# A change to a kernel

A Trainium2 kernel in raw Bass. Each change is traced through the code before it is run; then its result is given, and at the end why.

## The inputs

From the reference program:

~~~python
kernel_name = 'mk_gnn_preln_d2_gnn_r32_714f70'
~~~

The reference program's inputs, by name, type and shape:

~~~text
x: float32 [3125, 128]
src: int32 [53125]
dst: int32 [53125]
L0_gnn_W_in: float32 [128, 128]
L0_gnn_b_in: float32 [128]
L0_gnn_W1: float32 [128, 256]
L0_gnn_b1: float32 [256]
L0_gnn_W2: float32 [256, 128]
L0_gnn_b2: float32 [128]
L0_gnn_clearance: float32 [1]
L1_gnn_W1: float32 [128, 128]
L1_gnn_b1: float32 [128]
L1_gnn_W2: float32 [128, 128]
L1_gnn_b2: float32 [128]
~~~

## The kernel

This version passes the check below. Parts that the changes do not touch are left out, as marked.

~~~python
from contextlib import ExitStack
import concourse.bass as bass
from concourse import mybir
F32 = mybir.dt.float32
F16 = mybir.dt.float16
I32 = mybir.dt.int32
ALU = mybir.AluOpType
ACT = mybir.ActivationFunctionType
AX = mybir.AxisListType
NODES = 3125
P = 128
FULL = NODES // P
LAST = NODES - FULL * P
TILES = FULL + 1
SHORT = TILES - 1
STACK = 64
EDGES = 53125
FEAT = 128
HID = 256
STEPS = 12
DT = 0.5
EPS = 1e-5
GROUP_TILES = 4
GROUPS = [(0, 4), (4, 4), (8, 4), (12, 4), (16, 4), (21, 4), (20, 1)]
NG = len(GROUPS)
TAIL = NG - 1
SPANS = [(k0 * P, min(nt * P, NODES - k0 * P)) for k0, nt in GROUPS]
K_ORDER = [(k, g) for g, (k0, nt) in enumerate(GROUPS[:TAIL]) for k in range(k0, k0 + nt) if k != SHORT]
K_ORDER += [(SHORT, TAIL - 1), (GROUPS[TAIL][0], TAIL)]
WIN = 5
WINDOWS = NODES // WIN
WQ = 125
WCOLS = WINDOWS // WQ
WROW = TILES * WIN
SLOTS = 128
CHUNK = EDGES // WQ
BANK_WIN = 4
# ... lines 38 to 43 stand in the diff
TURNS = CHUNK // SUB
OPEN = 1
SCRATCH = TILES * FEAT + 512 + 128 + 1024 + 256 + 512
SPLIT_TOP = 14
LN_SCALE = 2.0**11
def gnn_kernel(nc, x, src, dst, W_in, b_in, W1, b1, W2, b2, clearance, G1, gb1, G2, gb2, out):
    ctx = ExitStack()
    with ctx:
        def sb(name, shape, dt):
            return ctx.enter_context(nc.sbuf_tensor(name, shape, dt))
        def sem(name):
            return ctx.enter_context(nc.semaphore(name))
# ... lines 56 to 61 stand in the diff
        adj = adj_flat[:, 0:TILES * NODES].rearrange("p (k d) -> p k d", k=TILES)
        state = sb("state", [P, TILES, FEAT], F32)
        hi = sb("hi", [P, TILES, FEAT], F16)
        lo = sb("lo", [P, TILES, FEAT], F16)
        w_in = sb("w_in", [FEAT, FEAT], F32)
        w1 = sb("w1", [FEAT, HID], F32)
        w2 = sb("w2", [FEAT, 2, FEAT], F32)
        wg = sb("wg", [FEAT, 2, FEAT], F32)
        bias = sb("bias", [P, 4, FEAT], F32)
# ... lines 71 to 77 stand in the diff
        def col(n):
            at[0] += n
# ... lines 80 to 85 stand in the diff
        unscale = col(STEPS + 1)
        now_unscale = col(1)
        next_scale = col(1)
        top = col(4)
        mean_var = col(TILES * 2)
        ln_a = col(TILES)
        ln_b = col(TILES)
        dinv_col = col(TILES)
        part_max = col(8)
        deg = col(TILES)
# ... lines 96 to 102 stand in the diff
        agg = [scratch[:, o:o + 512], scratch[:, o + 512:o + 640]]
        o += 640
        hid = [scratch[:, o:o + 1024].rearrange("p (h n) -> p h n", h=2),
# ... lines 106 to 108 left out
        act_out = scratch[:, o:o + 512]
        stats = scratch[:, o:o + TILES * 6].rearrange("p (k s) -> p k s", s=6)
        ones_row = scratch[0:1, o - 256:o - 128]
# ... lines 112 to 130 stand in the diff
        o += 2 * CHUNK
        e_sk = scratch[0:WQ, o:o + CHUNK]
        e_raw = scratch[0:WQ, o + CHUNK:o + 2 * CHUNK]
# ... lines 134 to 148 left out
        room = adj_flat[0:WQ, :].bitcast(F32)
        roomi = adj_flat[0:WQ, :].bitcast(I32)
        o = [0]
# ... lines 152 to 184 stand in the diff
        ps_hid = [ps[:, 3, :], ps[:, 4, :]]
# ... lines 186 to 203 stand in the diff
        s_deg1 = sem("degrees_with_loops")
        s_sqrt = sem("degree_roots_ready")
        s_norms = sem("degree_norms_ready")
        s_norms_out = sem("degree_norms_stored")
        s_norms_in = sem("inverse_degrees_loaded")
        s_var = sem("variances_ready")
        s_std = sem("deviations_ready")
        s_y = sem("entry_rows_ready")
# ... lines 212 to 219 stand in the diff
        s_lr = [sem(f"one_hots_ready{u}") for u in range(2)]
        s_mm = [sem(f"windows_multiplied{u}") for u in range(2)]
        s_ev = [sem(f"windows_stored{u}") for u in range(2)]
        s_last = [sem(f"last_window_{n}") for n in ("one_hots", "multiplied", "stored")]
        s_now = sem("step_scales_ready")
        s_hi = sem("hi_ready")
# ... lines 226 to 233 left out
        s_upd = sem("state_updated")
# ... lines 235 to 270 left out
        def rows(t, dram, g):
            k0, nt = GROUPS[g]
# ... lines 273 to 279 left out
        def tiles_of(t, g):
            k0, nt = GROUPS[g]
            return t[:, k0:k0 + nt, :].rearrange("p k f -> p (k f)")
        def window_layout(a):
            return a.rearrange("(g q d) -> q g d", g=WCOLS, q=WQ)
        @block.sync
# ... lines 286 to 310 stand in the diff
                sp.wait_ge(s_last[2], 1)
                sp.dma_start(e_raw.bitcast(I32), dst.rearrange("(p c) -> p c", c=CHUNK)).then_inc(g_in, 16)
                sp.dma_start(e_sk.bitcast(I32), src.rearrange("(p c) -> p c", c=CHUNK)).then_inc(g_in, 16)
                with sp.Fori(0, 5) as j:
                    with sp.Fori(0, TILES) as k:
                        sp.wait_ge(g_kept, j * TILES + k + 1 + OPEN)
                        sp.dma_start(rest_dram[bass.ds(k, 1), :, bass.ds(j * BLOCK, BLOCK)].rearrange("k p d -> p (k d)"),
                                     g_rest).then_inc(g_store, 16)
                    sp.wait_ge(g_degk, j + 1 + OPEN)
                    sp.dma_start(deg_dram[bass.ds(j * BLOCK, BLOCK)].rearrange("(a n) -> a n", a=1),
                                 g_deg).then_inc(g_degs, 16)
                sp.wait_ge(g_store, 16 * (5 * TILES + OPEN))
                sp.wait_ge(g_degs, 16 * (5 + OPEN))
                sp.dma_start(rest_dram[SHORT, STACK:P, :], rest_dram[SHORT, 0:STACK, :]).then_inc(g_pair, 16)
# ... lines 325 to 374 left out
            for g in range(NG):
                sp.wait_ge(c_use[1], g + 1)
                for sbuf, dram in rows(state, out, g):
                    sp.dma_start(dram, sbuf).then_inc(s_res, 16)
            sp.wait_ge(s_res, 16 * (NG + 1))
# ... lines 380 to 413 stand in the diff
                pool.wait_ge(s_last[2], 1)
                nc.gpsimd.iota(c625, pattern=[[1, BLOCK]], base=0, channel_multiplier=0, **big).then_inc(g_count, 1)
        @block.tensor
# ... lines 417 to 474 stand in the diff
            with pe.If(missed != 0):
                pe.wait_ge(s_last[2], 1)
                pe.wait_ge(g_conv, 1)
                def tile_sum(j, number, left):
                    first = (j * (TILES + 1) + number) * TURNS
                    pe.wait_ge(g_ready, first + 1)
                    for b, (c0, n) in enumerate(HALVES):
                        nc.tensor.matmul(ps[:, b, 0:n], g_zero, c625[:, c0:c0 + n], start=True, stop=False)
                    with pe.Fori(0, TURNS) as c:
                        pe.wait_ge(g_ready, first + c + 1)
                        for s in range(SUB):
                            for b, (c0, n) in enumerate(HALVES):
                                mm = nc.tensor.matmul(ps[:, b, 0:n], left(s), gR[:, s, c0:c0 + n],
                                                      start=False, stop=False)
                        mm.then_inc(g_done, 1)
                    for b, (c0, n) in enumerate(HALVES):
                        mm = nc.tensor.matmul(ps[:, b, 0:n], g_zero, c625[:, c0:c0 + n], start=False, stop=True)
                    mm.then_inc(g_tile, 1)
                with pe.Fori(0, 5) as j:
                    with pe.Fori(0, TILES) as k:
                        pe.wait_ge(g_kept, j * TILES + k + OPEN)
                        pe.wait_ge(g_degk, j + OPEN)
# ... lines 497 to 551 left out
            for layer in range(2):
                def product(g):
# ... lines 554 to 557 left out
                    for i in range(nt):
                        mm = nc.tensor.matmul(ps_out[g == TAIL][:, i * FEAT:(i + 1) * FEAT],
                                              agg[g == TAIL][:, i * P:(i + 1) * P], wg[:, layer, :],
                                              start=True, stop=True)
                    mm.then_inc(c_out[layer], 1)
# ... lines 563 to 569 left out
                if layer == 0:
                    pe.wait_ge(s_mx, 1)
                    nc.tensor.transpose(ps[0:1, 7, 0:P], part_max[:, 7:8], ident[:, :]).then_inc(s_mxT, 1)
# ... lines 573 to 576 left out
        def _(act):
            def split_hi(group, state_count, factor):
                act.wait_ge(s_upd, state_count)
                nc.scalar.activation(tiles_of(hi, group), tiles_of(state, group), ACT.Copy, scale=factor
# ... lines 581 to 607 stand in the diff
                ps[:, 6, 0:BANK_WIN * WROW].rearrange("p (k c) -> p k c", k=TILES)[:, :, 0:WIN],
                ACT.Copy).then_inc(s_last[2], 1)
            act.wait_ge(s_deg1, 1)
            nc.scalar.activation(root[0:WQ, :], root[0:WQ, :], ACT.Sqrt).then_inc(s_sqrt, 1)
            with act.Fori(0, STEPS) as t:
                def gelu(g):
                    n = SPANS[g][1]
                    act.wait_ge(s_out, t * NG + (g if g < TAIL else 0) + OPEN)
                    for h in range(2):
                        act.wait_ge(s_hid, t * 2 * NG + 2 * g + h + 1 + OPEN)
                        nc.scalar.activation(hid[g == TAIL][:, h, 0:n], ps_hid[h][:, 0:n], ACT.Gelu,
                                             bias=b1c[:, h:h + 1], scale=now_unscale
                                             ).then_inc(s_gelu, 1)
                def tanh(g):
                    n = GROUPS[g][1] * FEAT
                    act.wait_ge(s_bias, t * NG + g + 1)
                    act.wait_ge(s_upd, (t + 1) * NG + g)
# ... lines 625 to 644 left out
            nc.scalar.activation(ln_a[:, :], ln_b[:, :], ACT.Sqrt).then_inc(s_x2s, 1)
# ... lines 646 to 651 left out
        def _(dve):
            chain = [0]
            def link(ins):
                chain[0] += 1
                ins.then_inc(s_v, 1)
                dve.wait_ge(s_v, chain[0])
# ... lines 658 to 674 stand in the diff
                link(V.tensor_scalar(bound[:, t + 1:t + 2], bound[:, t:t + 1], decay, 1.0 / (2 * DT),
                                     ALU.mult, ALU.add))
            def power_of_two(dst_, inverse, src_):
                link(V.tensor_scalar(dst_.bitcast(I32), src_.bitcast(I32), 0x7F800000, None, ALU.bitwise_and))
                link(V.tensor_scalar(inverse.bitcast(I32), dst_.bitcast(I32), -1.0, float(254 << 23),
# ... lines 680 to 685 stand in the diff
                for g, (k0, nt) in enumerate(GROUPS):
                    ready(g)
                    for k in range(k0, k0 + nt):
                        last = V.bn_stats(stats[:, k, :], state[:, k, :])
                link(last)
                for k in range(TILES):
# ... lines 692 to 715 stand in the diff
                if k1 < k0 + nt:
                    V.scalar_tensor_tensor(out=hi[STACK:P, SHORT, :], in0=values[0:STACK, SHORT, :],
                                           scalar=factor[0:STACK, :],
                                           in1=hi[0:STACK, SHORT, :], op0=ALU.mult, op1=ALU.subtract)
                return V.scalar_tensor_tensor(out=lo[:, k0:k1, :], in0=values[:, k0:k1, :], scalar=factor,
                                              in1=hi[:, k0:k1, :], op0=ALU.mult, op1=ALU.subtract)
            def split_lo(group, hi_count, factor):
                dve.wait_ge(s_hi, hi_count)
# ... lines 724 to 796 stand in the diff
            with dve.If(missed != 0):
                dve.wait_ge(s_last[2], 1)
                dve.wait_ge(g_in, 32)
# ... lines 800 to 805 left out
                def turns(j, number, with_left):
                    first_turn = (j * (TILES + 1) + number) * TURNS
                    with dve.Fori(0, TURNS) as c:
                        dve.wait_ge(g_conv, j * per_block + number + 2)
                        dve.wait_ge(g_done, first_turn + c + OPEN)
# ... lines 811 to 818 left out
                with dve.Fori(0, 5) as j:
# ... lines 820 to 835 left out
                    for b, (c0, n_) in enumerate(HALVES):
                        last = V.tensor_copy(g_deg[:, c0:c0 + n_], ps[0:1, b, 0:n_])
                    last.then_inc(g_degk, 1)
                    V.tensor_scalar(e_dst, e_dst, -float(BLOCK), None, ALU.add).then_inc(g_conv, 1)
                dve.wait_ge(g_degl, 16)
            V.tensor_scalar(root[0:WQ, :], deg[0:WQ, :], 1.0, None, ALU.add).then_inc(s_deg1, 1)
# ... lines 842 to 844 left out
            V.reciprocal(dinv[0:WQ, :], root[0:WQ, :]).then_inc(s_norms, 1)
# ... lines 846 to 849 left out
            with dve.Fori(0, STEPS) as t:
                def means(g):
                    c0, n_ = SPANS[g]
                    dve.wait_ge(s_agg, t * NG + g + 1)
                    dve.wait_ge(s_hid, t * 2 * NG + (2 * g if g < TAIL else 0) + OPEN)
                    V.tensor_tensor(agg[g == TAIL][:, 0:n_], ps_agg[2 if g == TAIL else g % 2][:, 0:n_],
                                    row[:, c0:c0 + n_], ALU.mult).then_inc(s_aggT, 1)
                def add_bias(g):
                    nt = GROUPS[g][1]
                    dve.wait_ge(s_out, t * NG + g + 1 + OPEN)
                    p_ = ps_out[g == TAIL][:, 0:nt * FEAT].rearrange("p (k f) -> p k f", f=FEAT)
                    V.tensor_tensor(p_, p_, bias_of(1, nt), ALU.add).then_inc(s_bias, 1)
# ... lines 862 to 868 stand in the diff
                dve.wait_ge(s_hi, (t + 1) * NG)
                dve.wait_ge(s_lo, (t + 1) * NG)
                V.tensor_scalar(now_unscale, unscale[:, bass.ds(t, 1)], 1.0, None, ALU.mult)
                V.tensor_scalar(next_scale, scale[:, bass.ds(t + 1, 1)], 1.0, None, ALU.mult).then_inc(s_now, 1)
# ... lines 873 to 883 left out
                add_bias(TAIL - 1)
                update(TAIL - 1)
                for g in range(3, TAIL - 1):
# ... lines 887 to 894 stand in the diff
            V.tensor_tensor(diag, diag, ident[:, :].rearrange("p (o d) -> p o d", o=1).broadcast_to((P, TILES - 1, P)),
                            ALU.add)
            corner = aflat[0:LAST, FULL * step:FULL * step + LAST]
            V.tensor_tensor(corner, corner, ident[0:LAST, 0:LAST], ALU.add)
            corner = aflat[STACK:STACK + LAST, FULL * step:FULL * step + LAST]
            V.tensor_tensor(corner, corner, ident[STACK:STACK + LAST, STACK:STACK + LAST], ALU.add).then_inc(s_diag, 1)
            dve.wait_ge(s_upd, (STEPS + 1) * NG)
            dve.wait_ge(s_lo, (STEPS + 1) * NG)
            for g in range(NG):
                dve.wait_ge(s_xr[g], 16 * parts(g))
                k0, nt = GROUPS[g]
# ... lines 906 to 909 left out
                V.scalar_tensor_tensor(out=state[:, k0:k1, :], in0=state[:, k0:k1, :], scalar=DT,
                                       in1=xload[:, k0:k1, :], op0=ALU.mult, op1=ALU.add).then_inc(s_x2, 1)
# ... lines 912 to 935 left out
            for layer in range(2):
# ... lines 937 to 943 left out
                def rows_out(g):
# ... lines 945 to 950 left out
                    ins = V.scalar_tensor_tensor(out=a_, in0=p_, scalar=back, in1=bias_of(2 + layer, nt),
# ... lines 952 to 1009 left out
~~~

## The check

Each version is built for the chip and then run in the instruction-level simulator with its race detector on. The run must end, and the outputs must be finite and agree with the reference within bounds. A version can fail by a data race, a semaphore race, a deadlock, NaN or inf, wrong values, a read of memory that it has not written, or a refusal by the build. The simulator fills memory that was never written with NaN and refuses most reads of bytes that still belong to an earlier tile.

## Change 1, to the kernel above

~~~diff
--- before.py
+++ after.py
@@ -38,6 +38,9 @@
 BANKS = 3
 BATCH = BANKS * BANK_WIN
 BATCHES = WINDOWS // BATCH
+ENTRY_BATCHES = 32
+PACK = 4096
+LANES = 32
 BLOCK = NODES // 5
 HALVES = [(0, 313), (313, BLOCK - 313)]
 SUB = 5
@@ -56,6 +59,7 @@
         rdeg_dram = nc.dram_tensor("rdeg_scratch", (NODES,), F32).ap()
         dinv_dram = nc.dram_tensor("dinv_scratch", (NODES,), F32).ap()
         deg_dram = nc.dram_tensor("deg_scratch", (NODES,), F32).ap()
+        packed_dram = nc.dram_tensor("packed_scratch", (EDGES,), I32).ap()
         x2_dram = nc.dram_tensor("x2_scratch", (NODES, FEAT), F32).ap()
         rest_dram = nc.dram_tensor("rest_scratch", (TILES, P, NODES), F16).ap()
         adj_flat = sb("adj", [P, TILES * NODES + 1], F16)
@@ -71,7 +75,7 @@
         b1c = sb("b1c", [FEAT, 2], F32)
         ident = sb("ident", [P, P], F32)
         rest_tile = sb("rest_tile", [P, GROUP_TILES * P], F16)
-        cols = sb("cols", [128, 296], F32)
+        cols = sb("cols", [128, 300], F32)
         flag = sb("flag", [1, 1], I32)
         scratch = sb("scratch", [128, SCRATCH], F32)
         at = [0]
@@ -80,6 +84,11 @@
             return cols[:, at[0] - n:at[0]]
         decay = col(1)
         keep = col(1)
+        now_keep = col(1)
+        first_scale = col(1)
+        deg_sum = col(1)
+        ones_col = col(1)
+        total = col(1)
         bound = col(STEPS + 1)
         pow2 = col(STEPS + 1)
         scale = col(STEPS + 1)
@@ -96,7 +105,7 @@
         rdeg = col(TILES)
         root = col(TILES)
         dinv = col(TILES)
-        assert at[0] <= 296
+        assert at[0] <= 300
         row = scratch[:, 0:NODES]
         xload = scratch[:, 0:TILES * FEAT].rearrange("p (k f) -> p k f", f=FEAT)
         o = TILES * FEAT
@@ -112,19 +121,21 @@
         assert o + 512 == SCRATCH
         half = scratch[:, :].bitcast(F16)
         nl, nr = 128 * BATCH, WROW * BATCH
-        count4 = half[:, 0:128 * BANK_WIN].rearrange("p (i w) -> p i w", w=BANK_WIN)
+        count_l = half[:, 0:128 * BANK_WIN].rearrange("p (i w) -> p i w", w=BANK_WIN)
         o = 128 * BANK_WIN
+        count_r = half[:, o:o + WROW * BANK_WIN].rearrange("p (i w) -> p i w", w=BANK_WIN)
+        o += WROW * BANK_WIN
         Lb, Rb = [], []
         for _ in range(2):
             Lb.append(half[:, o:o + nl].rearrange("p (b i w) -> p b i w", b=BANKS, w=BANK_WIN))
             Rb.append(half[:, o + nl:o + nl + nr].rearrange("p (b i w) -> p b i w", b=BANKS, w=BANK_WIN))
             o += nl + nr
-        src_lo = half[:, o:o + WINDOWS]
-        key = half[:, o + 626:o + 626 + WINDOWS]
+        key_l = half[:, o:o + WINDOWS]
+        key_r = half[:, o + 626:o + 626 + WINDOWS]
         o += 1252
         assert o <= SCRATCH * 2
-        yT = [scratch[:, 768 + 512 * i:1280 + 512 * i] for i in range(2)]
-        etanh = [scratch[:, 1792 + 512 * i:2304 + 512 * i] for i in range(2)]
+        late = adj_flat[:, 0:(TILES - 1) * NODES].bitcast(F32).rearrange("p (r c) -> p r c", c=NODES)
+        yT = [late[:, 4 * i:4 * i + 4, 1302:1302 + P] for i in range(2)]
         o = 0
         e_dst = scratch[0:WQ, o:o + CHUNK]
         e_src = scratch[0:WQ, o + CHUNK:o + 2 * CHUNK]
@@ -152,33 +163,31 @@
         def place(n, like=room):
             o[0] += n
             return like[:, o[0] - n:o[0]]
-        first_i = place(1, roomi)
+        e_in_d = place(CHUNK + 1, roomi)
+        e_in_s = place(CHUNK, roomi)
+        chunk_d = place(CHUNK + 2)
         first = place(1)
         thresholds = place(WINDOWS)
-        below = place((WINDOWS + 1) // 2).bitcast(F16)[:, 0:WINDOWS]
-        ones16 = place(64).bitcast(F16)
-        wbase = place(WCOLS)
-        chunk_f = place(WCOLS)
-        chunk_i = place(WCOLS, roomi)
+        past = place(WINDOWS)
+        here = place(WINDOWS)
+        packed = place(CHUNK, roomi)
         found = place(WCOLS)
         start_f = place(WCOLS)
         start_i = place(WCOLS, roomi)
-        rows_i = place(WCOLS * CHUNK, roomi).rearrange("p (g c) -> p g c", g=WCOLS)
+        wfirst = place(WCOLS)
+        wbase = place(WCOLS)
         junk = place(WCOLS * CHUNK).rearrange("p (g c) -> p g c", g=WCOLS)
         n = WCOLS * SLOTS
-        wdst_i = place(n, roomi).rearrange("p (g e) -> p g e", g=WCOLS)
-        wsrc_i = place(n, roomi).rearrange("p (g e) -> p g e", g=WCOLS)
-        wdst = place(n).rearrange("p (g e) -> p g e", g=WCOLS)
-        rem_i = place(n, roomi)
-        quot_i = place(n, roomi)
-        rem = place(n)
-        over = place(n)
-        inside = place(n)
-        keyf = place(n)
-        hits = place(n * WIN).rearrange("p (g d e) -> p g d e", g=WCOLS, d=WIN)
-        deg_sum = place(1)
-        ones_f = place(128)
-        total = place(1)
+        wedge_i = place(n, roomi).rearrange("p (g e) -> p g e", g=WCOLS)
+        wedge = place(n).rearrange("p (g e) -> p g e", g=WCOLS)
+        tall, talli = adj_flat[:, :].bitcast(F32), adj_flat[:, :].bitcast(I32)
+        edge_i = place(WINDOWS, talli)
+        lane_i = place(WINDOWS, talli)
+        row_i = place(WINDOWS, talli)
+        ones16 = place(1, tall).bitcast(F16)
+        o[0] += o[0] % 2
+        steps16 = place((WIN + 1) * (WINDOWS + 1) // 2, tall).bitcast(F16)[:, 0:(WIN + 1) * WINDOWS].rearrange(
+            "p (d q) -> p d q", d=WIN + 1)
         assert o[0] <= TILES * NODES // 2
         ps = ctx.enter_context(nc.psum_tensor("ps", [128, 8, 512], F32))
         ps_agg = [ps[:, 0, :], ps[:, 1, :], ps[:, 2, :]]
@@ -186,18 +195,25 @@
         ps_out = [ps[:, 5, :], ps[:, 6, :]]
         s_x = [sem(f"x_loaded{g}") for g in range(NG)]
         s_w = sem("weights_loaded")
-        s_first = sem("chunk_firsts_loaded")
-        s_const = sem("constants_made")
-        s_below = sem("compares_made")
-        s_chunk = sem("chunks_counted")
-        s_chunk_i = sem("chunk_numbers_ready")
-        s_rows = [sem(f"chunk_rows_loaded{g}") for g in range(WCOLS)]
+        s_dst = sem("destinations_loaded")
+        s_src = sem("sources_loaded")
+        s_b_in = sem("entry_weights_loaded")
+        s_const = sem("search_constants_made")
+        s_ident = sem("identity_made")
+        s_counts = sem("one_hot_counts_made")
+        s_here = sem("chunk_choices_ready")
+        s_packed = sem("packed_edges_ready")
+        s_packed_out = sem("packed_edges_stored")
+        s_chunk = sem("chunk_rows_ready")
         s_start = sem("window_starts_ready")
-        s_wedges = sem("window_edges_loaded")
-        s_keys = sem("window_keys_ready")
-        s_keysT = sem("window_keys_transposed")
-        s_wd = sem("window_destinations_ready")
-        s_hits = sem("window_hits_ready")
+        s_wedges = [sem(f"window_edges_loaded{g}") for g in range(WCOLS)]
+        s_keys = sem("window_edges_based")
+        s_keysT = sem("window_edges_transposed")
+        s_edge = sem("slot_edges_ready")
+        s_bits = sem("slot_fields_ready")
+        s_steps = sem("destination_steps_ready")
+        s_counted = sem("destination_steps_summed")
+        s_ln = sem("norm_factors_ready")
         s_deg = sem("degrees_counted")
         s_degsum = sem("degrees_summed")
         s_flag = sem("flag_ready")
@@ -212,8 +228,6 @@
         s_yT = sem("entry_rows_transposed")
         s_yTc = sem("entry_columns_copied")
         s_e = sem("entry_products_ready")
-        s_eb = sem("entry_biased")
-        s_et = sem("entry_tanh_ready")
         s_v = sem("vector_chain")
         s_kc = sem("window_keys_copied")
         s_tab = sem("scale_tables_ready")
@@ -286,25 +300,23 @@
         def _(sp):
             for done in (g_store, g_degs):
                 sp.sem_inc(done, 16 * OPEN)
-            with nc.allow_non_contiguous_dma("125 single integers"):
-                sp.dma_start(first_i, dst.rearrange("(p c) -> p c", c=CHUNK)[:, 0:1]).then_inc(s_first, 16)
+            d_v = dst.rearrange("(p c) -> p c", c=CHUNK)
+            s_v_ = src.rearrange("(p c) -> p c", c=CHUNK)
+            d_next = dst[CHUNK:EDGES].rearrange("(p c) -> p c", c=CHUNK)
             sp.wait_ge(s_pad, 1)
+            sp.dma_start(e_in_d[0:112, 0:CHUNK], d_v[0:112, :]).then_inc(s_dst, 16)
+            sp.dma_start(e_in_d[112:WQ, 0:CHUNK], d_v[112:WQ, :]).then_inc(s_dst, 16)
+            with nc.allow_non_contiguous_dma("the first edge of the next row of each"):
+                sp.dma_start(e_in_d[0:WQ - 1, CHUNK:CHUNK + 1], d_next[:, 0:1]).then_inc(s_dst, 16)
+            sp.dma_start(e_in_s[0:112, :], s_v_[0:112, :]).then_inc(s_src, 16)
+            sp.dma_start(e_in_s[112:WQ, :], s_v_[112:WQ, :]).then_inc(s_src, 16)
             for g in range(NG):
                 for sbuf, dram in rows(state, x, g):
                     sp.dma_start(sbuf, dram).then_inc(s_x[g], 16)
-            sp.dma_start(w_in[:, :], W_in).then_inc(s_w, 16)
-            sp.dma_start(w1[:, :], W1).then_inc(s_w, 16)
-            sp.dma_start(w2[:, :, :], W2.rearrange("(h p) f -> p h f", p=FEAT)).then_inc(s_w, 16)
-            sp.dma_start(wg[:, 0, :], G1).then_inc(s_w, 16)
-            sp.dma_start(wg[:, 1, :], G2).then_inc(s_w, 16)
-            for i, b in enumerate((b_in, b2, gb1, gb2)):
-                sp.dma_start(bias[:, i, :], b.rearrange("(a f) -> a f", a=1).broadcast_to((P, FEAT))
-                             ).then_inc(s_w, 16)
-            with nc.allow_non_contiguous_dma("a bias of 256 as two columns"):
-                sp.dma_start(b1c[:, :], b1.rearrange("(h p) -> p h", p=FEAT)).then_inc(s_w, 16)
-            with nc.allow_non_contiguous_dma("one float on every partition"):
-                sp.dma_start(decay, clearance.rearrange("(a f) -> a f", a=1).broadcast_to((128, 1))
-                             ).then_inc(s_w, 16)
+            sp.wait_ge(s_packed, 1)
+            p_v = packed_dram.rearrange("(p c) -> p c", c=CHUNK)
+            sp.dma_start(p_v[0:112, :], packed[0:112, :]).then_inc(s_packed_out, 16)
+            sp.dma_start(p_v[112:WQ, :], packed[112:WQ, :]).then_inc(s_packed_out, 16)
             sp.wait_ge(s_flag, 1)
             missed = sp.value_load(flag[0:1, 0:1], min_val=0, max_val=1)
             with sp.If(missed != 0):
@@ -380,34 +392,35 @@
         @block.gpsimd
         def _(pool):
             big = dict(allow_small_or_imprecise_dtypes=True)
+            nc.gpsimd.memset(e_in_d[:, CHUNK:CHUNK + 1], 1 << 20)
             nc.gpsimd.memset(state[:, SHORT, :], 0.0).then_inc(s_pad, 1)
             nc.gpsimd.iota(thresholds, pattern=[[WIN, WINDOWS]], base=0, channel_multiplier=0, **big)
-            nc.gpsimd.iota(wbase, pattern=[[WQ * WIN, WCOLS]], base=0, channel_multiplier=WIN, **big)
-            nc.gpsimd.memset(ones_f, 1.0)
-            nc.gpsimd.memset(ones16, 1.0).then_inc(s_const, 1)
-            nc.gpsimd.memset(ident[:, :], 0.0).then_inc(s_const, 1)
-            pool.wait_ge(s_const, 2)
+            nc.gpsimd.iota(chunk_d[:, CHUNK + 1:CHUNK + 2], pattern=[[0, 1]], base=0, channel_multiplier=CHUNK, **big)
+            nc.gpsimd.iota(wfirst, pattern=[[WQ * WIN, WCOLS]], base=0, channel_multiplier=WIN, **big).then_inc(s_const, 1)
+            nc.gpsimd.memset(ident[:, :], 0.0).then_inc(s_ident, 1)
+            pool.wait_ge(s_ident, 1)
+            nc.gpsimd.memset(ones16, 1.0)
+            nc.gpsimd.memset(ones_col, 1.0)
+            nc.gpsimd.memset(ones_row, 1.0)
             nc.gpsimd.affine_select(out=ident[:, :], in_=ident[:, :], compare_op=ALU.not_equal, fill=1.0,
-                                    base=0, pattern=[[-1, P]], channel_multiplier=1)
-            nc.gpsimd.iota(count4, pattern=[[1, 128], [0, BANK_WIN]], base=1, channel_multiplier=0, **big
-                           ).then_inc(s_const, 1)
+                                    base=0, pattern=[[-1, P]], channel_multiplier=1).then_inc(s_ident, 1)
             nc.gpsimd.memset(lo[:, SHORT, :], 0.0)
-            nc.gpsimd.memset(dinv_col[:, SHORT:TILES], 0.0).then_inc(s_const, 1)
-            pool.wait_ge(s_chunk_i, 1)
+            nc.gpsimd.memset(dinv_col[:, SHORT:TILES], 0.0)
+            nc.gpsimd.iota(count_l, pattern=[[1, 128], [0, BANK_WIN]], base=0, channel_multiplier=0, **big)
+            nc.gpsimd.iota(count_r.rearrange("p (k d) w -> p k d w", d=WIN), pattern=[[1, TILES], [LANES, WIN], [0, BANK_WIN]],
+                           base=0, channel_multiplier=0, **big).then_inc(s_counts, 1)
+            pool.wait_ge(s_packed_out, 32)
             for g in range(WCOLS):
+                pool.wait_ge(s_start, g + 1)
                 nc.gpsimd.indirect_dma_start(
-                    rows_i[:, g, :], None, dst.rearrange("(n o) -> n o", o=1),
-                    bass.IndirectOffsetOnAxis(ap=chunk_i[:, g:g + 1], axis=0)).then_inc(s_rows[g], 16)
-            pool.wait_ge(s_start, 1)
-            for g in range(WCOLS):
-                for rows, edges in ((wdst_i, dst), (wsrc_i, src)):
-                    nc.gpsimd.indirect_dma_start(
-                        rows[:, g, :], None, edges.rearrange("(n o) -> n o", o=1),
-                        bass.IndirectOffsetOnAxis(ap=start_i[:, g:g + 1], axis=0)).then_inc(s_wedges, 16)
-            pool.wait_ge(s_wd, 1)
-            for d in range(WIN):
-                last = nc.gpsimd.tensor_scalar(hits[:, :, d, :], wdst, float(d), None, ALU.is_equal)
-            last.then_inc(s_hits, 1)
+                    wedge_i[:, g, :], None, packed_dram.rearrange("(n o) -> n o", o=1),
+                    bass.IndirectOffsetOnAxis(ap=start_i[:, g:g + 1], axis=0)).then_inc(s_wedges[g], 16)
+            pool.wait_ge(s_ln, 1)
+            for g, (k0, nt) in enumerate(GROUPS):
+                for k in range(k0, k0 + nt):
+                    last = nc.gpsimd.tensor_scalar(state[:, k, :], state[:, k, :], ln_a[:, k:k + 1], ln_b[:, k:k + 1],
+                                                   ALU.mult, ALU.add)
+                last.then_inc(s_y, 1)
             pool.wait_ge(s_flag, 1)
             missed = pool.value_load(flag[0:1, 0:1], min_val=0, max_val=1)
             with pool.If(missed != 0):
@@ -417,58 +430,66 @@
         def _(pe):
             for done in (*s_mm, g_done, s_restu, s_hid, s_out):
                 pe.sem_inc(done, OPEN)
-            pe.wait_ge(s_below, 1)
+            pe.wait_ge(s_here, 1)
             for g in range(WCOLS):
-                mm = nc.tensor.matmul(ps[0:WQ, 7, g:g + 1], below[:, g * WQ:(g + 1) * WQ], ones16[:, 0:1],
-                                      start=True, stop=True)
-            mm.then_inc(s_chunk, 1)
+                nc.tensor.matmul(ps[0:WQ, g, 0:CHUNK + 2], here[:, g * WQ:(g + 1) * WQ], chunk_d, start=True, stop=True
+                                 ).then_inc(s_chunk, 1)
+            pe.wait_ge(s_ident, 2)
+            for g in range(WCOLS):
+                pe.wait_ge(s_keys, g + 1)
+                nc.tensor.transpose(ps[:, g, 0:WQ], wedge[:, g, :], ident[0:WQ, 0:WQ]).then_inc(s_keysT, 1)
+            pe.wait_ge(s_steps, 1)
+            for g in range(WCOLS):
+                for d in range(WIN + 1):
+                    mm = nc.tensor.matmul(ps[0:WQ, 6, g * (WIN + 1) + d:g * (WIN + 1) + d + 1],
+                                          steps16[:, d, g * WQ:(g + 1) * WQ], ones16[:, 0:1], start=True, stop=True)
+            mm.then_inc(s_counted, 1)
+            pe.wait_ge(s_deg, 1)
+            nc.tensor.matmul(ps[0:1, 6, 64:65], deg_sum[0:WQ, :], ones_col[0:WQ, :], start=True, stop=True
+                             ).then_inc(s_degsum, 1)
             def entry_transpose(g):
                 k0, nt = GROUPS[g]
                 pe.wait_ge(s_y, g + 1)
-                if g >= 2:
-                    pe.wait_ge(s_yTc, g - 1)
+                if g == 0:
+                    pe.wait_ge(s_flag, 1)
+                else:
+                    pe.wait_ge(s_yTc, g)
                 for i in range(nt):
-                    mm = nc.tensor.transpose(ps[:, g % 2, i * P:(i + 1) * P], state[:, k0 + i, :], ident[:, :])
+                    mm = nc.tensor.transpose(ps[:, 6, i * P:(i + 1) * P], state[:, k0 + i, :], ident[:, :])
                 mm.then_inc(s_yT, 1)
             def entry_product(g):
                 k0, nt = GROUPS[g]
+                pe.wait_ge(s_b_in, 32)
                 pe.wait_ge(s_yTc, g + 1)
-                if g >= 2:
-                    pe.wait_ge(s_et, g - 1)
+                if g >= 1:
+                    pe.wait_ge(s_upd, g)
+                nc.tensor.matmul(ps[:, 7, 0:nt * FEAT], ones_row, bias[0:1, 0:1, :].broadcast_to((1, nt, FEAT)),
+                                 start=True, stop=False)
                 for i in range(nt):
-                    mm = nc.tensor.matmul(ps[:, 2 + g % 2, i * FEAT:(i + 1) * FEAT],
-                                          yT[g % 2][:, i * P:(i + 1) * P], w_in[:, :], start=True, stop=True)
+                    mm = nc.tensor.matmul(ps[:, 7, i * FEAT:(i + 1) * FEAT], yT[g % 2][:, i, :], w_in[:, :],
+                                          start=False, stop=(i == nt - 1))
                 mm.then_inc(s_e, 1)
-            pe.wait_ge(s_const, 4)
-            pe.wait_ge(s_w, 16 * 11)
-            entry_transpose(0)
-            for g in range(NG):
-                if g + 1 < NG:
-                    entry_transpose(g + 1)
-                entry_product(g)
-            pe.wait_ge(s_keys, 1)
-            pe.wait_ge(s_et, NG)
-            for n, t in enumerate((rem, keyf)):
-                for g in range(WCOLS):
-                    mm = nc.tensor.transpose(ps[:, 2 * n + g // 4, (g % 4) * WQ:(g % 4 + 1) * WQ],
-                                             t[:, g * SLOTS:(g + 1) * SLOTS], ident[0:WQ, 0:WQ])
-            mm.then_inc(s_keysT, 1)
-            pe.wait_ge(s_deg, 1)
-            nc.tensor.matmul(ps[0:WQ, 7, 8:9], ones_f[:, 0:WQ], deg_sum, start=True, stop=True).then_inc(s_degsum, 1)
-            pe.wait_ge(s_kc, 1)
             def window(buf, w, bank, place):
                 b, i_ = w // BANK_WIN, w % BANK_WIN
                 target = bank[:, 0:BANK_WIN * WROW].rearrange("p (k c) -> p k c", k=TILES)
                 return nc.tensor.matmul(target[:, :, place * WIN:(place + 1) * WIN], Lb[buf][:, b, :, i_],
                                         Rb[buf][:, b, :, i_].rearrange("p (k d) -> p k d", d=WIN),
                                         start=True, stop=True)
-            with pe.Fori(0, BATCHES // 2) as i:
+            def multiply(u, i):
+                pe.wait_ge(s_lr[u], i + 1)
+                pe.wait_ge(s_ev[u], i + OPEN)
+                for w in range(BATCH):
+                    mm = window(u, w, ps[:, 3 * u + w // BANK_WIN, :], w % BANK_WIN)
+                mm.then_inc(s_mm[u], 1)
+            for b in range(ENTRY_BATCHES):
+                multiply(b % 2, b // 2)
+                if b % 4 == 2 and b // 4 < NG:
+                    entry_transpose(b // 4)
+                if b % 4 == 0 and 1 <= b // 4 <= NG:
+                    entry_product(b // 4 - 1)
+            with pe.Fori(ENTRY_BATCHES // 2, BATCHES // 2) as i:
                 for u in range(2):
-                    pe.wait_ge(s_lr[u], i + 1)
-                    pe.wait_ge(s_ev[u], i + OPEN)
-                    for w in range(BATCH):
-                        mm = window(u, w, ps[:, 3 * u + w // BANK_WIN, :], w % BANK_WIN)
-                    mm.then_inc(s_mm[u], 1)
+                    multiply(u, i)
             pe.wait_ge(s_last[0], 1)
             window(0, 0, ps[:, 6, :], 0).then_inc(s_last[1], 1)
             missed = pe.value_load(flag[0:1, 0:1], min_val=0, max_val=1)
@@ -581,27 +602,61 @@
                                      ).then_inc(s_hi, 1)
             for done in (*s_ev, s_gelu, s_tanh):
                 act.sem_inc(done, OPEN)
+            with nc.allow_non_contiguous_dma("one float on every partition"):
+                act.dma_start(decay, clearance.rearrange("(a f) -> a f", a=1).broadcast_to((128, 1))).then_inc(s_w, 16)
+            act.dma_start(w_in[:, :], W_in).then_inc(s_b_in, 16)
+            act.dma_start(bias[0:1, 0, :], b_in.rearrange("(a f) -> a f", a=1)).then_inc(s_b_in, 16)
+            act.dma_start(w1[:, :], W1).then_inc(s_w, 16)
+            act.dma_start(w2[:, :, :], W2.rearrange("(h p) f -> p h f", p=FEAT)).then_inc(s_w, 16)
+            act.dma_start(wg[:, 0, :], G1).then_inc(s_w, 16)
+            act.dma_start(wg[:, 1, :], G2).then_inc(s_w, 16)
+            for i, b in enumerate((b2, gb1, gb2)):
+                act.dma_start(bias[:, i + 1, :], b.rearrange("(a f) -> a f", a=1).broadcast_to((P, FEAT))
+                              ).then_inc(s_w, 16)
+            with nc.allow_non_contiguous_dma("a bias of 256 as two columns"):
+                act.dma_start(b1c[:, :], b1.rearrange("(h p) -> p h", p=FEAT)).then_inc(s_w, 16)
+            def slot_edges(g):
+                act.wait_ge(s_keysT, g + 1)
+                nc.scalar.activation(edge_i[:, g * WQ:(g + 1) * WQ], ps[:, g, 0:WQ], ACT.Copy).then_inc(s_edge, 1)
+            def slot_keys(g):
+                act.wait_ge(s_bits, g + 1)
+                q = slice(g * WQ, (g + 1) * WQ)
+                nc.scalar.activation(key_l[:, q], row_i[:, q], ACT.Copy)
+                nc.scalar.activation(key_r[:, q], lane_i[:, q], ACT.Copy).then_inc(s_kc, 1)
+            slot_edges(0)
+            for g in range(1, WCOLS):
+                slot_edges(g)
+                slot_keys(g - 1)
+            slot_keys(WCOLS - 1)
             act.wait_ge(s_var, 1)
             nc.scalar.activation(ln_a[:, :], ln_b[:, :], ACT.Sqrt).then_inc(s_std, 1)
-            act.wait_ge(s_tab, 1)
-            for g in range(NG):
-                n = GROUPS[g][1] * FEAT
-                act.wait_ge(s_eb, g + 1)
+            def entry_copy(g):
+                nt = GROUPS[g][1]
+                act.wait_ge(s_yT, g + 1)
                 if g >= 2:
-                    act.wait_ge(s_upd, g - 1)
-                nc.scalar.activation(etanh[g % 2][:, 0:n], ps[:, 2 + g % 2, 0:n], ACT.Tanh).then_inc(s_et, 1)
-                if g >= 1:
-                    split_hi(g - 1, g, scale[:, 0:1])
-            split_hi(TAIL, NG, scale[:, 0:1])
-            with act.Fori(0, BATCHES // 2) as i:
+                    act.wait_ge(s_e, g - 1)
+                nc.scalar.activation(yT[g % 2][:, 0:nt, :], ps[:, 6, 0:nt * P].rearrange("p (k f) -> p k f", f=P),
+                                     ACT.Relu).then_inc(s_yTc, 1)
+            def entry_tanh(g):
+                act.wait_ge(s_e, g + 1)
+                nc.scalar.activation(tiles_of(state, g), ps[:, 7, 0:GROUPS[g][1] * FEAT], ACT.Tanh).then_inc(s_upd, 1)
+            def evict(u, i):
+                act.wait_ge(s_mm[u], i + 1 + OPEN)
+                nc.scalar.activation(
+                    adj[:, :, bass.ds((i * 2 + u) * BATCH * WIN, BATCH * WIN)].rearrange(
+                        "p k (b c) -> p b k c", b=BANKS),
+                    ps[:, 3 * u:3 * u + 3, 0:BANK_WIN * WROW].rearrange(
+                        "p b (k c) -> p b k c", k=TILES), ACT.Copy).then_inc(s_ev[u], 1)
+            for b in range(ENTRY_BATCHES):
+                evict(b % 2, b // 2)
+                if b % 4 == 2 and b // 4 < NG:
+                    entry_copy(b // 4)
+                if b % 4 == 0 and 1 <= b // 4 <= NG:
+                    entry_tanh(b // 4 - 1)
+                    split_hi(b // 4 - 1, b // 4, first_scale)
+            with act.Fori(ENTRY_BATCHES // 2, BATCHES // 2) as i:
                 for u in range(2):
-                    act.wait_ge(s_mm[u], i + 1 + OPEN)
-                    act.wait_ge(s_kc, 1)
-                    nc.scalar.activation(
-                        adj[:, :, bass.ds((i * 2 + u) * BATCH * WIN, BATCH * WIN)].rearrange(
-                            "p k (b c) -> p b k c", b=BANKS),
-                        ps[:, 3 * u:3 * u + 3, 0:BANK_WIN * WROW].rearrange(
-                            "p b (k c) -> p b k c", k=TILES), ACT.Copy).then_inc(s_ev[u], 1)
+                    evict(u, i)
             act.wait_ge(s_last[1], 1)
             nc.scalar.activation(
                 adj[:, :, NODES - WIN:NODES],
@@ -658,17 +713,30 @@
             V = nc.vector
             for done in (g_kept, g_degk, s_aggT):
                 dve.sem_inc(done, OPEN)
-            dve.wait_ge(s_first, 16)
-            dve.wait_ge(s_const, 3)
-            link(V.tensor_copy(first, first_i))
-            V.tensor_scalar(below, thresholds, first, None, ALU.is_gt).then_inc(s_below, 1)
-            dve.wait_ge(s_chunk, 1)
-            link(V.tensor_scalar(chunk_f, ps[0:WQ, 7, 0:WCOLS], -1.0, 0.0, ALU.add, ALU.max))
-            link(V.tensor_scalar(chunk_f, chunk_f, float(CHUNK), None, ALU.mult))
-            V.tensor_copy(chunk_i, chunk_f).then_inc(s_chunk_i, 1)
-            dve.wait_ge(s_w, 16 * 11)
+            dve.wait_ge(s_const, 1)
+            link(V.tensor_scalar(wbase, wfirst, float(PACK), None, ALU.mult))
+            dve.wait_ge(s_dst, 48)
+            link(V.tensor_copy(first, e_in_d[:, 0:1]))
+            V.memset(first[0:1, :], -1.0)
+            link(V.tensor_copy(chunk_d[:, 0:CHUNK + 1], e_in_d))
+            link(V.tensor_scalar(past, thresholds, chunk_d[:, CHUNK:CHUNK + 1], None, ALU.is_gt))
+            V.scalar_tensor_tensor(out=here, in0=thresholds, scalar=first, in1=past, op0=ALU.is_gt, op1=ALU.subtract
+                                   ).then_inc(s_here, 1)
+            dve.wait_ge(s_src, 32)
+            V.scalar_tensor_tensor(out=packed, in0=e_in_d[:, 0:CHUNK], scalar=float(PACK), in1=e_in_s, op0=ALU.mult,
+                                   op1=ALU.add).then_inc(s_packed, 1)
+            for g in range(WCOLS):
+                dve.wait_ge(s_chunk, g + 1)
+                link(V.tensor_scalar(junk[:, g, :], ps[0:WQ, g, 0:CHUNK], wfirst[:, g:g + 1], 0.0, ALU.is_lt, ALU.add,
+                                     accum_out=found[:, g:g + 1]))
+                link(V.tensor_scalar(start_f[:, g:g + 1], found[:, g:g + 1], ps[0:WQ, g, CHUNK + 1:CHUNK + 2], 0.0,
+                                     ALU.add, ALU.max))
+                V.tensor_scalar(start_i[:, g:g + 1], start_f[:, g:g + 1], float(EDGES - SLOTS), None, ALU.min
+                                ).then_inc(s_start, 1)
+            dve.wait_ge(s_w, 16 * 9)
             link(V.tensor_scalar(keep, decay, 0.0, -DT, ALU.max, ALU.mult))
             link(V.tensor_scalar(keep, keep, 1.0, None, ALU.add))
+            V.tensor_scalar(now_keep, keep, 1 / DT, None, ALU.mult)
             link(V.scalar_tensor_tensor(out=decay, in0=keep, scalar=-1.0, in1=keep, op0=ALU.mult, op1=ALU.max))
             link(V.memset(bound[:, 0:1], 2.0))
             for t in range(STEPS):
@@ -680,6 +748,7 @@
                                      ALU.mult, ALU.add))
             power_of_two(pow2, scale, bound)
             link(V.tensor_scalar(scale, scale, 2.0**SPLIT_TOP, None, ALU.mult))
+            V.tensor_scalar(first_scale, scale[:, 0:1], 1 / DT, None, ALU.mult)
             V.tensor_scalar(unscale, pow2, 2.0**-SPLIT_TOP * DT, None, ALU.mult).then_inc(s_tab, 1)
             mv = mean_var[:, :].rearrange("p (k s) -> p k s", s=2)
             def statistics(ready):
@@ -692,24 +761,35 @@
                     last = V.bn_aggr(mv[:, k, :], stats[:, k, :])
                 link(last)
                 return V.tensor_scalar(ln_b[:, :], mv[:, :, 1], EPS, None, ALU.add)
-            for g in range(WCOLS):
-                dve.wait_ge(s_rows[g], 16)
-                last = V.tensor_scalar(junk[:, g, :], rows_i[:, g, :], wbase[:, g:g + 1], 0.0, ALU.is_lt, ALU.add,
-                                       accum_out=found[:, g:g + 1])
-            link(last)
-            link(V.tensor_tensor(start_f, found, chunk_f, ALU.add))
-            link(V.tensor_scalar(start_f, start_f, float(EDGES - SLOTS), None, ALU.min))
-            V.tensor_copy(start_i, start_f).then_inc(s_start, 1)
             statistics(lambda g: dve.wait_ge(s_x[g], 16 * parts(g))).then_inc(s_var, 1)
+            def key_group(g):
+                dve.wait_ge(s_wedges[g], 16)
+                V.tensor_scalar(wedge[:, g, :], wedge_i[:, g, :], wbase[:, g:g + 1], float(LANES * 1023), ALU.subtract,
+                                ALU.min).then_inc(s_keys, 1)
+            def key_fields(g):
+                dve.wait_ge(s_edge, g + 1)
+                q = slice(g * WQ, (g + 1) * WQ)
+                V.tensor_scalar(row_i[:, q], edge_i[:, q], P - 1, None, ALU.bitwise_and)
+                V.tensor_scalar(lane_i[:, q], edge_i[:, q], 7, None, ALU.arith_shift_right).then_inc(s_bits, 1)
+            key_group(0)
+            for g in range(1, WCOLS):
+                key_group(g)
+                key_fields(g - 1)
+            key_fields(WCOLS - 1)
             dve.wait_ge(s_std, 1)
             link(V.reciprocal(ln_a[:, :], ln_a[:, :]))
-            link(V.scalar_tensor_tensor(out=ln_b[:, :], in0=mv[:, :, 0], scalar=-1.0, in1=ln_a[:, :],
-                                        op0=ALU.mult, op1=ALU.mult))
-            for g, (k0, nt) in enumerate(GROUPS):
-                for k in range(k0, k0 + nt):
-                    last = V.tensor_scalar(state[:, k, :], state[:, k, :], ln_a[:, k:k + 1], ln_b[:, k:k + 1],
-                                           ALU.mult, ALU.add)
-                last.then_inc(s_y, 1)
+            V.scalar_tensor_tensor(out=ln_b[:, :], in0=mv[:, :, 0], scalar=-1.0, in1=ln_a[:, :], op0=ALU.mult,
+                                   op1=ALU.mult).then_inc(s_ln, 1)
+            dve.wait_ge(s_kc, WCOLS)
+            for d in range(WIN + 1):
+                last = V.tensor_scalar(steps16[:, d, :], key_r, float(LANES * d), None, ALU.is_ge)
+            last.then_inc(s_steps, 1)
+            dve.wait_ge(s_counted, 1)
+            sums = ps[0:WQ, 6, 0:WCOLS * (WIN + 1)].rearrange("p (g d) -> p g d", d=WIN + 1)
+            link(V.tensor_copy(root[0:WQ, :].rearrange("p (g d) -> p g d", d=WIN), sums[:, :, 1:WIN + 1]))
+            link(V.tensor_tensor(deg[0:WQ, :].rearrange("p (g d) -> p g d", d=WIN), sums[:, :, 0:WIN],
+                                 root[0:WQ, :].rearrange("p (g d) -> p g d", d=WIN), ALU.subtract))
+            V.tensor_reduce(deg_sum[0:WQ, :], deg[0:WQ, :], AX.X, ALU.add).then_inc(s_deg, 1)
             def lo_of(group, values, factor):
                 k0, nt = GROUPS[group]
                 k1 = min(k0 + nt, FULL)
@@ -724,73 +804,30 @@
                 lo_of(group, state, factor).then_inc(s_lo, 1)
             def bias_of(row_, nt):
                 return bias[:, row_:row_ + 1, :].broadcast_to((P, nt, FEAT))
-            def entry_copy(g):
-                n = GROUPS[g][1] * P
-                dve.wait_ge(s_yT, g + 1)
-                if g >= 2:
-                    dve.wait_ge(s_e, g - 1)
-                V.tensor_scalar(yT[g % 2][:, 0:n], ps[:, g % 2, 0:n], 0.0, None, ALU.max).then_inc(s_yTc, 1)
-            def entry_bias(g):
-                nt = GROUPS[g][1]
-                dve.wait_ge(s_e, g + 1)
-                p_ = ps[:, 2 + g % 2, 0:nt * FEAT].rearrange("p (k f) -> p k f", f=FEAT)
-                V.tensor_tensor(p_, p_, bias_of(0, nt), ALU.add).then_inc(s_eb, 1)
-            def entry_state(g):
-                n = GROUPS[g][1] * FEAT
-                dve.wait_ge(s_et, g + 1)
-                V.tensor_scalar(tiles_of(state, g), etanh[g % 2][:, 0:n], 1 / DT, None, ALU.mult).then_inc(s_upd, 1)
-            entry_copy(0)
-            for g in range(NG):
-                if g + 1 < NG:
-                    entry_copy(g + 1)
-                entry_bias(g)
-                if g >= 1:
-                    entry_state(g - 1)
-                if g >= 2:
-                    split_lo(g - 2, g - 1, scale[:, 0:1])
-            entry_state(TAIL)
-            split_lo(TAIL - 1, TAIL, scale[:, 0:1])
-            split_lo(TAIL, NG, scale[:, 0:1])
-            n = WCOLS * SLOTS
-            dve.wait_ge(s_wedges, 16 * 2 * WCOLS)
-            flat = "p g e -> p (g e)"
-            base = wbase.rearrange("p (g o) -> p g o", o=1).broadcast_to((WQ, WCOLS, SLOTS))
-            V.tensor_tensor(wdst, wdst_i, base, ALU.subtract).then_inc(s_wd, 1)
-            e_ = wsrc_i.rearrange(flat)
-            V.tensor_scalar(rem_i, e_, P - 1, None, ALU.bitwise_and)
-            link(V.tensor_scalar(quot_i, e_, 7, None, ALU.logical_shift_right))
-            w_ = wdst.rearrange(flat)
-            V.tensor_scalar(rem, rem_i, 1.0, None, ALU.add)
-            V.tensor_scalar(over, w_, 0.0, None, ALU.is_ge)
-            link(V.scalar_tensor_tensor(out=keyf, in0=quot_i, scalar=float(WIN), in1=w_, op0=ALU.mult, op1=ALU.add))
-            link(V.scalar_tensor_tensor(out=inside, in0=w_, scalar=float(WIN), in1=over, op0=ALU.is_lt, op1=ALU.mult))
-            V.scalar_tensor_tensor(out=keyf, in0=keyf, scalar=1.0, in1=inside, op0=ALU.add, op1=ALU.mult
-                                   ).then_inc(s_keys, 1)
-            dve.wait_ge(s_hits, 1)
-            link(V.tensor_reduce(deg[0:WQ, :].rearrange("p (g d) -> p g d", g=WCOLS), hits, AX.X, ALU.add))
-            V.tensor_reduce(deg_sum, deg[0:WQ, :], AX.X, ALU.add).then_inc(s_deg, 1)
-            dve.wait_ge(s_degsum, 1)
-            link(V.tensor_copy(total, ps[0:WQ, 7, 8:9]))
-            V.tensor_scalar(flag[0:1, 0:1], total[0:1, :], float(EDGES), None, ALU.not_equal).then_inc(s_flag, 1)
-            dve.wait_ge(s_keysT, 1)
-            for n_, t_ in enumerate((src_lo, key)):
-                V.tensor_copy(t_[:, 0:4 * WQ], ps[:, 2 * n_, 0:4 * WQ])
-                last = V.tensor_copy(t_[:, 4 * WQ:5 * WQ], ps[:, 2 * n_ + 1, 0:WQ])
-            last.then_inc(s_kc, 1)
-            dve.wait_ge(s_kc, 1)
             def one_hots(u, first_window, nw):
                 b, w = max(nw // BANK_WIN, 1), min(nw, BANK_WIN)
-                for buf, keys in ((Lb[u], src_lo), (Rb[u], key)):
+                for buf, keys, counts in ((Lb[u], key_l, count_l), (Rb[u], key_r, count_r)):
                     m = buf.shape[2]
                     k_ = keys[:, bass.ds(first_window, nw)].rearrange("p (b o w) -> p b o w", o=1, w=w)
-                    c_ = count4[:, 0:m, 0:w].rearrange("p (o i) w -> p o i w", o=1)
+                    c_ = counts[:, :, 0:w].rearrange("p (o i) w -> p o i w", o=1)
                     last_ = V.tensor_tensor(buf[:, 0:b, :, 0:w], c_.broadcast_to((128, b, m, w)),
                                             k_.broadcast_to((128, b, m, w)), ALU.is_equal)
                 return last_
-            with dve.Fori(0, BATCHES // 2) as i:
+            def batch(u, i):
+                dve.wait_ge(s_mm[u], i + OPEN)
+                one_hots(u, (i * 2 + u) * BATCH, BATCH).then_inc(s_lr[u], 1)
+            dve.wait_ge(s_counts, 1)
+            for b in range(ENTRY_BATCHES):
+                batch(b % 2, b // 2)
+                if b == 0:
+                    dve.wait_ge(s_degsum, 1)
+                    link(V.tensor_copy(total[0:1, :], ps[0:1, 6, 64:65]))
+                    V.tensor_scalar(flag[0:1, 0:1], total[0:1, :], float(EDGES), None, ALU.not_equal).then_inc(s_flag, 1)
+                if b % 4 == 2 and 1 <= b // 4 <= NG:
+                    split_lo(b // 4 - 1, b // 4, first_scale)
+            with dve.Fori(ENTRY_BATCHES // 2, BATCHES // 2) as i:
                 for u in range(2):
-                    dve.wait_ge(s_mm[u], i + OPEN)
-                    one_hots(u, (i * 2 + u) * BATCH, BATCH).then_inc(s_lr[u], 1)
+                    batch(u, i)
             dve.wait_ge(s_mm[0], BATCHES // 2 + OPEN)
             one_hots(0, WINDOWS - 1, 1).then_inc(s_last[0], 1)
             missed = dve.value_load(flag[0:1, 0:1], min_val=0, max_val=1)
@@ -862,7 +899,7 @@
                 def update(g):
                     n_ = GROUPS[g][1] * FEAT
                     dve.wait_ge(s_tanh, t * NG + g + 1 + OPEN)
-                    V.scalar_tensor_tensor(out=tiles_of(state, g), in0=tiles_of(state, g), scalar=keep[:, :],
+                    V.scalar_tensor_tensor(out=tiles_of(state, g), in0=tiles_of(state, g), scalar=now_keep,
                                            in1=act_out[:, 0:n_], op0=ALU.mult, op1=ALU.add).then_inc(s_upd, 1)
                 def next_lo(g):
                     split_lo(g, (t + 1) * NG + g + 1, next_scale[:, :])
@@ -887,8 +924,10 @@
                     next_lo(g)
                 add_bias(TAIL)
                 update(TAIL)
-                for g in range(TAIL - 1, NG):
-                    next_lo(g)
+                next_lo(TAIL - 1)
+                dve.wait_ge(s_hi, (t + 2) * NG)
+                V.tensor_copy(now_keep, keep)
+                next_lo(TAIL)
             aflat = adj_flat
             step = NODES + P
             diag = aflat[:, 0:(TILES - 1) * step].rearrange("p (k r) -> p k r", r=step)[:, :, 0:P]
~~~

### Trace

1. The hunks in order.
 - Constants `ENTRY_BATCHES`, `PACK`, `LANES`; new `packed_dram`; `cols` grows to 300 columns with five new ones.
 - Scratch views `count_l`, `count_r`, `key_l`, `key_r`; `yT` moves into `adj_flat`, `etanh` goes.
 - The `room` layout and semaphores change.
 - SP loads all edges and stores `packed`. Pool makes constants, gathers windows and applies the norm.
 - PE selects chunk rows in banks 0-4, transposes, counts in bank 6, and runs entry work in banks 6 and 7 between window batches.
 - ACT issues the weight loads, makes keys, and does relu, tanh and evictions.
 - DVE does the search, fields, degrees and batches. `now_keep` replaces `keep` in `update`.

2. Space. The columns are 2+52+2+4+50+75+8+100 = 293 before and 298 after, under 300. SBUF bytes: adj 156252, state 12800, hi and lo 12800, w_in 512, w1, w2 and wg 3072, bias 2048, b1c 8, ident 512, rest_tile 1024, cols 1200, flag 4, scratch 22528, in all 212760. With 32-byte padding it is 212832, within about 208 KiB (the Trainium skill's SBUF page). It fits narrowly.

3. Room offsets in fp32: e_in_d 0-426, e_in_s to 851, chunk_d to 1278, first 1279, thresholds to 1904, past 2529, here 3154, packed 3579, five small ones to 3604, junk 5729, wedge_i 6369, wedge 7009, edge_i 7634, lane_i 8259, row_i 8884, ones16 8885, steps16 8886-10764. The fp16 view holds 3756 for 3750. In scratch halves, count_l ends at 512, count_r at 1012, the buffers at 7084, key_l at 7709, key_r at 8335; ones_row is 9728-9984 and stats begin at 10240. Nothing overlaps.

4. Is the chunk choice one-hot? `memset(e_in_d[:, CHUNK:CHUNK + 1], 1 << 20)` precedes the `s_pad` increment; SP waits for it, then overwrites rows 0-123. Three DMAs give 48, and DVE waits for 48. `here` is (t > first) − (t > next). With first[0] = -1, t=0 picks row 0; a large t picks row 124, whose next is 1048576. The -1 memset follows a linked copy, and the next `link` closes it. `chunk_d` was copied from `e_in_d`, so the real first value survives. The matmul has K=125, M=125, N=427, inside a bank. Start = found + 425·chunk, then min 52997. `start_i` column g precedes `s_start` g+1, and Pool waits for exactly that.

5. Packed exactness. 3124·4096+3124 = 12799028 is below 2^24. Two stores give `s_packed_out` 32, and Pool waits 32, so DRAM is complete before a gather. Each gather has its own semaphore.

6. Keys. `wedge` = d·4096+src inside a window; row = src & 127, lane = 32d + (src>>7), at most 152. The cap 32736 gives lane 255, which `count_r` never holds. d=5 gives 160 or more, no match. Earlier edges in the clamped window give negative lanes through `arith_shift_right`. `count_r` holds k+32d at column 5k+d, as `window` reads it. Degrees are differences of counts at 32d and 32(d+1), for d=0..4. The values are small integers, exact in fp16.

7. Early PSUM. Bank g is first read by DVE for the starts; the transpose into it waits `s_keys` g+1, issued after those reads complete through links. For g=4 the last read, `junk` and `start_f`, is linked too. ACT reads bank g after `s_keysT` g+1. Bank 6 takes the counts, DVE links its reads, `s_deg` follows, and then column 64 is written. `entry_transpose(0)` waits `s_flag`, after DVE copied column 64. The first multiply into banks 0-2 needs `s_lr`, which follows `s_kc` 5 and so ACT's reads.

8. Constants. `ones16`, `ones_col` and `ones_row` are written on Pool before the affine_select that raises `s_ident` to 2; PE waits 2. The affine_select reads the memset identity after the wait on 1. `lo[:, SHORT]`, `dinv_col` and both counts precede `s_counts`, and DVE waits for that before batches and any `split_lo`.

9. Does `yT` in adj get trampled? Row r is tile 2r, fp16 columns 2604-2859. Batch b evicts columns 60b to 60b+59; b=31 ends at 1919, and column 2604 is met at b=43. The last `yT` read is product 6 at b=28, and ACT waits for its `s_e` before going on. Old data under it (thresholds, junk, edge_i and lane_i, steps16) was consumed before `s_deg`, hence before `s_flag` and the transpose. The first eviction has the whole DVE search behind it. Closed.

10. Entry trips. At b=2 PE transposes group 0 and ACT copies it; b=4 product 0, tanh 0, split_hi 0; b=6 DVE's `split_lo(0, 1)`. DVE has issued batches 0-6 by then, so PE and ACT can reach b=4. b=26 transposes group 6, b=28 multiplies it, b=30 splits it. Bank 7 for g≥1 waits `s_upd` g; bank 6 waits `s_yTc` g; `yT[g % 2]` reuse waits `s_e` g-1. No cycle appears. The dynamic loops run i=16..25, ending at batch 51; the final wait of 27 is met.

11. Product legality. The bias matmul has K=1 and 512 columns with start=True; later slices have start=False and add, since it set every written-bit (the Trainium skill's PSUM page). Whether the builder objects to a 2-D output beside a 3-D broadcast moving operand is not settled here; element counts agree, 512 or 128. `s_b_in` 32 covers w_in and the bias row.

12. Weights. ACT issues nine `s_w` DMAs: clearance, w1, w2, two wg, three biases, b1c. DVE waits 144. PE and ACT reach them later through DVE's semaphores. ACT no longer waits `s_tab`, but `first_scale` precedes `s_lr` on DVE, which precedes the `s_mm` ACT waits on.

13. State scale. State is now plain tanh, so `first_scale` = scale/DT gives the same hi, and `now_keep` = keep/DT gives the same first update. At t=0's end DVE waits `s_hi` 14, which follows the last update, then copies keep. `next_lo(TAIL)` carries the `s_lo` increment, and the next step waits `s_lo` 14 before an update. Both hazards close; at t=11 the wait is 91, which ACT's last split supplies.

14. Norm on Pool: SBUF only, after `s_ln`; statistics are done and PE waits `s_y` g+1. The group order matches. Pool waits `s_flag` only after this, so no cycle.

15. Forecast: no fault is found. The riskiest new access is `yT` inside the adjacency while evictions run; `ENTRY_BATCHES = 32` keeps them at columns up to 1919, and the wait on `s_e` ends its use first. Remaining doubt is the broadcast bias operand, the narrow space and unprinted lines. A pass is expected.

Verdict before the run: it passes the check (chance of passing: 85 in 100).

### Result

The version passed the check.

## Why change 1 passed

A near version failed with a data race:

~~~text
RaceCondition: Single-core race (core 0)
READ(adj) without proper synchronization with prior op WRITE(adj) which is Pool instruction #13, but this READ is only synchronized with Pool instructions through #12.
Prior Instruction I-621 :  PL Memset out=[dt.float16@adj_set+17768:[[78126, 128], [1, 2]]] mode=Const constant=15360 
Current Instruction I-716 :  PE Matmult wait:S[destination_steps_ready]>=1 out=[dt.float32@ps_set+3072:[[4096, 125], [1, 1]]] in=[dt.float16@adj_set+17768:[[78126, 128], [1, 1]], dt.float16@adj_set+17772:[[78126, 128], [1, 125]]] start_tensor_calc=True stop_tensor_calc=True tile_size=(128, 128) tile_position=(0, 0) 
~~~

From that version to this one:

~~~diff
--- before.py
+++ after.py
@@ -400,9 +400,9 @@
             nc.gpsimd.memset(ident[:, :], 0.0).then_inc(s_ident, 1)
             pool.wait_ge(s_ident, 1)
-            nc.gpsimd.affine_select(out=ident[:, :], in_=ident[:, :], compare_op=ALU.not_equal, fill=1.0,
-                                    base=0, pattern=[[-1, P]], channel_multiplier=1).then_inc(s_ident, 1)
             nc.gpsimd.memset(ones16, 1.0)
             nc.gpsimd.memset(ones_col, 1.0)
             nc.gpsimd.memset(ones_row, 1.0)
+            nc.gpsimd.affine_select(out=ident[:, :], in_=ident[:, :], compare_op=ALU.not_equal, fill=1.0,
+                                    base=0, pattern=[[-1, P]], channel_multiplier=1).then_inc(s_ident, 1)
             nc.gpsimd.memset(lo[:, SHORT, :], 0.0)
             nc.gpsimd.memset(dinv_col[:, SHORT:TILES], 0.0)
@@ -925,7 +925,8 @@
                 add_bias(TAIL)
                 update(TAIL)
+                next_lo(TAIL - 1)
+                dve.wait_ge(s_hi, (t + 2) * NG)
                 V.tensor_copy(now_keep, keep)
-                for g in range(TAIL - 1, NG):
-                    next_lo(g)
+                next_lo(TAIL)
             aflat = adj_flat
             step = NODES + P
~~~

The weakest place is the constant column `ones16`, which Pool writes with its own increment missing. PE uses it in the `s_counted` matmuls. Before them its only wait on a Pool increment is `pe.wait_ge(s_ident, 2)`, and its last wait is `pe.wait_ge(s_steps, 1)`. The second wait comes from DVE, which by then has waited on Pool's `s_const` but not on `s_counts`.

What orders it is position: the three memsets of `ones16`, `ones_col` and `ones_row` stand before the `affine_select` that raises `s_ident` to 2. Each Q7 core takes Pool's instructions in order (skill page), so that increment covers them.

In the near version `affine_select` stood ahead of the memsets. The other hunk, around `now_keep`, touches neither `ones16` nor its reader. The message fits: PE is synchronized "only" through Pool instruction #12, and the prior write is Memset I-621, Pool #13. Its address, adj+17768 in fp16 elements, is word 8884, where `ones16` lies. The reader is I-716, a matmul waiting on `destination_steps_ready`.

The rule comes from the message and code: a wait on a compute instruction's increment covers that instruction and the compute instructions before it on its engine, not the one after. The same gap for `ones_col` in the near version is likely; not run. `ones_row` is read only after PE has waited for `s_y`, which Pool raises later than that memset.

On a chip. No chip run of this version is shown, and a pass in the simulator leaves that open.

The trace in hindsight. The forecast was right. Step 8 decided it: it places all three memsets before the `affine_select` and quotes PE's wait for 2, the very order the near version lacked. Step 15 ranks `yT` in the adjacency as riskiest; the near failure lay in step 8's constants instead, though both are closed with real lines. Recounts agree: 298 columns, 212760 bytes (212832 padded), `ones16` at word 8884, the `yT` columns from 2604 against evictions up to 1919, nine `s_w` loads for 144, and 27 for the last wait. The pass settles step 11's open doubt over the broadcast bias operand and step 2's narrow space, as far as the build and simulator go.

To carry over. When constants made on one engine share a later instruction's increment, check that each memset stands before the instruction carrying the increment the reader waits for, and that no other wait of the reader is being credited with it.
